# A change to a kernel

A Trainium2 kernel in raw Bass. Each change is traced through the code before it is run; then its result is given, and at the end why.

## The inputs

From the reference program:

~~~python
kernel_name = 'mk_hybrid_d1_jaxref_r8_90fca9'
~~~

The reference program's inputs, by name, type and shape:

~~~text
L0_attn_a_x: float32 [4, 1024, 128]
L0_attn_a_omega_proj_w: float32 [2016, 128]
L0_attn_a_omega_proj_b: float32 [2016]
L0_attn_a_omega_out_w: float32 [128, 64]
L0_attn_a_omega_out_b: float32 [128]
L0_attn_a_vq_proj_in_w: float32 [64, 128]
L0_attn_a_vq_proj_in_b: float32 [64]
L0_attn_a_vq_proj_out_w: float32 [128, 64]
L0_attn_a_vq_proj_out_b: float32 [128]
L0_attn_a_codebook: float32 [32, 64]
L0_attn_a_omega_mix: float32 []
L0_attn_a_vq_mix: float32 []
L0_attn_a_norm_w: float32 [128]
L0_attn_b_Wq: float32 [16, 8, 128]
L0_attn_b_bq: float32 [16, 8]
L0_attn_b_Wk: float32 [16, 8, 128]
L0_attn_b_bk: float32 [16, 8]
L0_attn_b_Wv: float32 [16, 8, 128]
L0_attn_b_bv: float32 [16, 8]
L0_attn_b_Wo: float32 [128, 128]
L0_attn_b_bo: float32 [128]
L0_ffn_router_w: float32 [8, 128]
L0_ffn_w1: float32 [8, 128, 256]
L0_ffn_w2: float32 [8, 256, 128]
~~~

## The kernel

This version passes the check below. Parts that the changes do not touch are left out, as marked.

~~~python
from contextlib import ExitStack
import concourse.bass as bass
from concourse import mybir
ALU = mybir.AluOpType
ACT = mybir.ActivationFunctionType
AX = mybir.AxisListType
F32 = mybir.dt.float32
F32R = mybir.dt.float32r
I32 = mybir.dt.int32
U32 = mybir.dt.uint32
P = 128
B, L, D = 4, 1024, 128
TPB = L // P
# ... lines 14 to 19 stand in the diff
CH = HID // P
H, DH = 16, 8
HG = 4
NG = H // HG
RB = 32
STEPS = 2 * TPB
BSTEPS = NG * STEPS
LN_EPS, RMS_EPS, NORM_EPS = 1e-5, 1e-6, 1e-12
RSQRT_MAGIC = 1597463007.0
OMEGA_HALF = OD * OD // 2
C_ID, C_NMQ, C_NMK, C_IOTA, C_ONE, C_END = 0, 128, 129, 130, 162, 163
def ds(start, n):
    return bass.ds(start, n)
# ... lines 33 to 46 left out
def hybrid_layer(nc, a, out):
    ctx = ExitStack()
    with ctx:
        def sb(name, shape, dt=F32):
            return ctx.enter_context(nc.sbuf_tensor(name, shape, dt))
        def ps(name, shape, dt=F32):
            return ctx.enter_context(nc.psum_tensor(name, shape, dt))
        def sem(name):
            return ctx.enter_context(nc.semaphore(name))
        x = sb("x", [P, B * TPB * D])
        hTh = sb("hTh", [P, 4 * BLK], F32R)
        hTl = sb("hTl", [P, 4 * BLK], F32R)
        w1h = sb("w1h", [P, E * HID], F32R)
        w1l = sb("w1l", [P, E * HID], F32R)
        w2s = sb("w2s", [P, E * CH, D])
        Km = sb("Km", [P, NG, HG, L], F32R)
        Q = sb("Q", [P, NG, L], F32R)
        PB = sb("PB", [P, 2, HG, BLK])
        SC = sb("SC", [P, 4096])
        VH = sb("VH", [P, 2048])
        Vg = sb("Vg", [P, 2, TPB, HG, RB])
        Kst = sb("Kst", [P, BLK], F32R)
        tr = sb("tr", [P, BLK], F32R)
# ... lines 70 to 74 left out
        woT = sb("woT", [P, D])
# ... lines 76 to 80 left out
        nwb = sb("nwb", [P, D])
        cbb = sb("cbb", [P, D])
        small = sb("small", [P, 64])
        ones = sb("ones", [1, P])
        wexp = sb("wexp", [P, TPK * E])
        hb = sb("hb", [P, TPK, D])
        ident = cst[:, C_ID:C_ID + P]
# ... lines 88 to 91 left out
        hTa = PB[:].rearrange("p a j n -> p (a j n)")
        w_om = SC[:]
        ob = SC[:, 0:1024].rearrange("p (t c) -> p t c", c=P)
        oT2 = SC[:, 1024:2048]
        MX = SC[:, 2048:2560].rearrange("p (t c) -> p t c", c=P)
        accS = SC[:, 2560:3072]
# ... lines 98 to 115 stand in the diff
        lg = sb("lg", [P, TPK, E])
        m8 = sb("m8", [P, TPK, 8])
        ix = sb("ix", [P, TPK, 8], U32)
        ixf = sb("ixf", [P, TPK, 2])
        dd = sb("dd", [P, TPK])
# ... lines 121 to 128 left out
        Ub = vgf[0:OD, 1024:1280].rearrange("p (b j) -> p b j", b=B)
        Nn = SC[0:OD, 2560:2816].rearrange("p (b j) -> p b j", b=B)
        Wout = vgf[0:OD, 1280:1408]
        Wouth = vgf[0:OD, 1408:1536]
        Mg = SC[:, 1536:2048].rearrange("p (b d) -> p b d", b=B)
        wpi = vgf[:, 1536:1600]
        wpo = vgf[0:VD, 1600:1728]
        code = vgf[0:VC, 1728:1792]
        coden = vgf[0:VC, 1792:1856]
        bpb = vgf[0:B, 1856:1920]
        crow = SC[0:1, 2048:2560].rearrange("p (b d) -> p b d", b=B)
        row = lgT[0:1, :].rearrange("p (k d) -> p k d", k=4)
        cbrow = vgf[0:1, 1920:2048]
# ... lines 142 to 148 left out
        ssn = sb("ssn", [VC, 2])
# ... lines 150 to 158 left out
        bvc = sb("bvc", [P, 1])
        mix = small[:, 0:1]
        vqm = small[:, 1:2]
        six = ps("six", [P, 6, BLK])
        big, s1 = six[:, 0:4], six[:, 4:6]
        se = six[:, 0:2]
        sm = six[:, 2:6].rearrange("p (r a) n -> p r (a n)", a=2)
        acc = ps("acc", [P, BLK])
        misc = ps("misc", [P, BLK])
        S = {n: sem(n) for n in (
            "x0_loaded", "x1_loaded", "x2_loaded", "x3_loaded", "cst_loaded", "w1_loaded", "w2_loaded",
            "wom_loaded", "vq_loaded", "attw_loaded", "wqk_loaded", "ub_loaded", "bu_loaded",
            "dve_step", "h_ready", "lnt_done", "ht_ready", "hlo_ready",
            "w1_split", "rw_split", "wqk_split", "km_zeroed", "pool_zeroed", "fills_done",
            "hm_ready", "vqp_done", "par_done", "par_taken", "ubt_done", "nn_ready", "om_done", "om_taken",
            "cn_ready", "cnt_done", "cnt_taken", "vsc_done", "oh_ready", "oht_done", "oht_taken", "code_done",
            "vq_ready", "crow_done", "crow_ready", "mg_ready", "cb_ready", "cbr_done", "cbr_taken", "cbb_done",
            "cbb_ready", "a2_done", "a2_sq", "t_ready", "x1_ready",
            "router_done", "lgt_stored", "lg_done", "lg_taken", "d_ready", "ed_ready",
            "hid_done", "relu_done", "sqv_done", "sqa_done", "y_done", "comb_done",
            "s2_done", "s1_done", "pv_done", "exp_done", "max_done", "acc_stored",
            "qkp_done", "qkp_taken", "qk_split", "km_stored", "mx_ready", "mxt_done", "q_shifted",
            "ot_done", "o_normed", "obt_done", "obt_stored", "wo_done", "x_added", "x_biased",
            "v_done", "v_stored", "vg_ready", "out_stored", "mx_zeroed")}
        G_ = S.__getitem__
        x_loaded = [G_(f"x{b}_loaded") for b in range(B)]
# ... lines 185 to 190 stand in the diff
            for b in range(B):
                sp.dma_start(x[:, b * L:(b + 1) * L], xv[:, b, :]).then_inc(x_loaded[b], 16)
                if b == 0:
                    sp.dma_start(cst[:], a["cst"]).then_inc(G_("cst_loaded"), 16)
            sp.dma_start(w1f.rearrange("p (e h) -> p e h", e=E),
                         a["w1"].rearrange("e d h -> d e h")).then_inc(G_("w1_loaded"), 16)
            sp.dma_start(w_om, a["w_om"]).then_inc(G_("wom_loaded"), 16)
            for dst, src in ((Wout, a["woutT"]), (wpi, a["wpiT"]), (wpo, a["wpoT"]), (code, a["cb"]),
                             (row[0:1, 0, :], a["bpo"]), (row[0:1, 1, :], a["bout"]), (row[0:1, 2, :], a["bo"]),
                             (bpc[:], a["bpi"].rearrange("a n -> n a")), (bpb, a["bpi"].broadcast_to([B, VD])),
                             (mix, a["mix"].broadcast_to([P, 1])), (vqm, a["vqm"].broadcast_to([P, 1])),
                             (nwb[:], a["nw"].broadcast_to([P, D])), (bvc[:], a["bv"].rearrange("a n -> n a"))):
                sp.dma_start(dst, src).then_inc(G_("vq_loaded"), 16)
            for dst, src in ((wqf[:, 0:NG * P], a["wqs"]), (wqf[:, NG * P:2 * NG * P], a["wks"]),
                             (rwf[:], a["rwT"])):
                sp.dma_start(dst, src).then_inc(G_("wqk_loaded"), 16)
# ... lines 207 to 225 stand in the diff
                    for j in range(HG):
                        sp.dma_start(Km[RB * j:RB * (j + 1), g, j, half * BLK:(half + 1) * BLK].bitcast(F32),
                                     Kst[RB * j:RB * (j + 1), :].bitcast(F32)).then_inc(G_("km_stored"), 16)
            sp.wait_ge(G_("km_zeroed"), 1)
            spread_keys(0, 0)
            spread_keys(1, 1)
            with sp.Fori(0, B - 1) as b:
# ... lines 233 to 237 left out
            with sp.Fori(0, B) as b:
                for u in range(2):
                    sp.wait_ge(G_("comb_done"), E * (NBLK + 2 * b + u + 1))
                    sp.dma_start(ov[:, ds(b, 1), u, :], x[:, ds(b * L + u * BLK, BLK)]
                                 .rearrange("p (o n) -> p o n", o=1)).then_inc(G_("out_stored"), 16)
            sp.wait_ge(G_("out_stored"), 16 * NBLK)
        @block.gpsimd
        def _(pl):
            pl.memset(ones[0:1, :], 1.0).then_inc(G_("fills_done"), 1)
# ... lines 247 to 250 left out
            pl.tensor_tensor(w1l[:], w1f, w1h[:].bitcast(F32), ALU.subtract).then_inc(G_("w1_split"), 1)
            pl.wait_ge(G_("wqk_loaded"), 48)
            pl.tensor_copy(rwh[:], rwf[:]).then_inc(G_("rw_split"), 1)
            pl.wait_ge(G_("rw_split"), 1)
            pl.tensor_tensor(rwl[:], rwf[:], rwh[:].bitcast(F32), ALU.subtract).then_inc(G_("rw_split"), 1)
# ... lines 256 to 258 left out
            def residual_add(n):
                pl.wait_ge(G_("t_ready"), n + 1)
                pl.tensor_tensor(x[:, n * BLK:(n + 1) * BLK], x[:, n * BLK:(n + 1) * BLK], tA[:, n % 2, :],
                                 ALU.add).then_inc(G_("x1_ready"), 1)
            for n in range(NBLK):
                residual_add(n)
            def low_part(kind, n):
                m = NBLK * (kind - 1) + n + 1
                pl.wait_ge(G_("ht_ready"), ln_count(kind, n))
                pl.tensor_tensor(hTl[:, ds((n % 4) * BLK, BLK)], hf_block(n), hTh[:, ds((n % 4) * BLK, BLK)]
                                 .bitcast(F32), ALU.subtract).then_inc(G_("hlo_ready"), 1)
                return m
            def hf_block(n):
                return VH[:, ds(1024 + (n % 2) * BLK, BLK)]
# ... lines 273 to 275 left out
            for s, (hi, lo) in enumerate(((wqh, wql), (wkh, wkl))):
                pl.tensor_copy(hi[:], wq4[:, s]).then_inc(G_("wqk_split"), 1)
                pl.wait_ge(G_("wqk_split"), 2 * s + 1)
                pl.tensor_tensor(lo[:], wq4[:, s], hi[:].bitcast(F32), ALU.subtract).then_inc(G_("wqk_split"), 1)
# ... lines 280 to 284 left out
            with pl.Fori(2, NBLK) as n:
                low_part(1, n)
            def bias_block(n):
                pl.wait_ge(G_("h_ready"), ln_count(2, n))
                xb = x[:, ds(n * BLK, BLK)].rearrange("p (t c) -> p t c", c=D)
                pl.tensor_tensor(xb, xb, cbb[:].rearrange("p (o c) -> p o c", o=1).broadcast_to([P, TPK, D]),
                                 ALU.add).then_inc(G_("x_biased"), 1)
            def group_values(g):
                v = Vst.rearrange("p (t h d) -> p t h d", t=TPB, d=DH)[:, :, HG * g:HG * (g + 1), :]
                pl.tensor_tensor(Vg[:, g % 2, :, :, 0:DH], v, one.broadcast_to([P, TPB, HG, DH]), ALU.mult).then_inc(G_("vg_ready"), 1)
# ... lines 295 to 299 left out
            pl.wait_ge(G_("cbb_ready"), 1)
# ... lines 301 to 319 left out
            attention_batch(B - 1, True)
            low_part(3, 0)
            with pl.Fori(1, NBLK) as n:
                low_part(3, n)
        @block.scalar
# ... lines 325 to 331 stand in the diff
                if n:
                    act.wait_ge(G_("a2_sq"), n)
                for i in range(TPK):
                    ins = act.activation(sqA[:, i * D:(i + 1) * D], big[:, n % 4, i * P:(i + 1) * P], ACT.Square,
                                         accum_out=ssq[:, n * TPK + i:n * TPK + i + 1])
                ins.then_inc(G_("a2_sq"), 1)
            def ht_out(kind, n, guard=None):
                act.wait_ge(G_("lnt_done"), ln_count(kind, n))
                if guard is not None:
                    act.wait_ge(*guard)
                act.activation(VH[:, ds(1024 + (n % 2) * BLK, BLK)], misc[:], ACT.Copy)
                act.activation(hTh[:, ds((n % 4) * BLK, BLK)], misc[:], ACT.Copy).then_inc(G_("ht_ready"), 1)
            def lo_free(kind, n):
                return G_("hlo_ready"), NBLK * (kind - 1) + n - 1
            def experts_block(f, n, last, beside=None):
                N = NBLK * f + n
                act.wait_ge(G_("router_done"), N + 1)
                act.activation(lgT[:], s1[0:E, 0, :], ACT.Copy).then_inc(G_("lgt_stored"), 1)
                for e in range(E):
                    for c in range(CH):
                        q = CH * e + c
                        act.wait_ge(G_("hid_done"), CH * E * N + q + 1)
                        if c == 0 and not (f == 0 and n_is(n, 0) and e < 2):
                            act.wait_ge(G_("sqv_done"), E * N + e - 1)
                        act.activation(relu_b[:, q % 4, :], big[:, q % 2, :], ACT.Relu
                                       ).then_inc(G_("relu_done"), 1)
                    act.wait_ge(G_("relu_done"), CH * E * N + CH * e + 2)
                    if not (f == 0 and n_is(n, 0) and e < 2):
                        act.wait_ge(G_("y_done"), E * N + e - 1)
                    act.activation(sq_b[:, 2 * (e % 2) + 1, :], relu_b[:, (CH * e + 1) % 4, :], ACT.Square
# ... lines 362 to 369 left out
            def n_is(n, v):
                return isinstance(n, int) and n == v
            def experts(f):
                kind = 2 * f + 1
                if f == 0:
                    act.wait_ge(G_("par_done"), 8)
                    act.wait_ge(G_("ub_loaded"), 32 * B)
                    ht_out(kind, 0)
                experts_block(f, 0, False, attention_end if f else None)
                with act.Fori(1, NBLK - 1) as n:
                    experts_block(f, n, False)
                experts_block(f, NBLK - 1, True, None if f else attention_start)
            def attention_start(e):
                if e == 0:
                    act.wait_ge(G_("attw_loaded"), 64)
                    act.activation(bqs, bqk[:, 0:NG], ACT.Copy, scale=DH ** -0.5).then_inc(G_("cb_ready"), 1)
# ... lines 386 to 393 left out
            def proj_out(count, task, g):
                act.wait_ge(G_("qkp_done"), count + task + 1)
                if not (isinstance(count, int) and count + task < 1):
# ... lines 397 to 399 left out
                act.activation(qf[:, task % 2, :], misc[:], ACT.Identity, bias=bias, scale=scale)
                act.activation(tr[:], misc[:], ACT.Identity, bias=bias, scale=scale
                               ).then_inc(G_("qkp_taken"), 1)
            def v_out(count, r):
                act.wait_ge(G_("v_done"), count + r + 1)
                act.activation(Vst[:, r * BLK:(r + 1) * BLK], misc[:], ACT.Copy).then_inc(G_("v_stored"), 1)
# ... lines 406 to 412 left out
            def output_rows(b, r):
                act.wait_ge(G_("obt_done"), 2 * b + r + 1)
                act.activation(oT2[:, r * BLK:(r + 1) * BLK], misc[:], ACT.Copy).then_inc(G_("obt_stored"), 1)
            def attention_batch(b, first, last):
                for k in range(BSTEPS):
                    g, kk = divmod(k, STEPS)
                    for j in range(HG):
                        act.wait_ge(G_("s2_done"), HG * (BSTEPS * b + k) + j + 1)
                        if j == 0 and not (first and k < 2):
                            act.wait_ge(G_("pv_done"), BSTEPS * b + k - 1)
                        act.activation(PB[:, k % 2, j, :], se[:, j % 2, :], ACT.Exp).then_inc(G_("exp_done"), 1)
                    if kk in (0, 8) and k > 0:
                        acc_out(b, k // 8 - 1, first)
                    if k == 0 and not first:
                        acc_out(b - 1, 7)
                    if k in (3, 8) and not first:
# ... lines 429 to 435 left out
                    if not last and g in (0, 1) and kk == 14:
                        ht_out(2, 2 * b + 2 + g, (G_("hlo_ready"), NBLK + 2 * b + 1 + g))
                    if last and g == 3 and kk == 9:
                        ht_out(3, 0, (G_("v_done"), 2 * B))
            def acc_out(b, i, first=False):
                act.wait_ge(G_("pv_done"), BSTEPS * b + 8 * (i + 1))
                if not (first and i == 0):
                    act.wait_ge(G_("ot_done"), 8 * b + i)
                act.activation(accS, acc[:], ACT.Copy).then_inc(G_("acc_stored"), 1)
# ... lines 445 to 451 left out
        def _(dve):
            link = Chain(dve, G_("dve_step"))
            def rsqrt(v, y, t):
                yi = y.bitcast(I32)
                link(dve.tensor_scalar(yi, v.bitcast(I32), 1, None, ALU.arith_shift_right))
                link(dve.tensor_scalar(yi, yi, -1.0, RSQRT_MAGIC, ALU.mult, ALU.add))
                for _ in range(3):
# ... lines 459 to 504 stand in the diff
            link(dve.tensor_tensor(v4n[:], v4[:], v4[:], ALU.mult))
            link(dve.reduce_sum(ssn[0:B, 1:2], v4n[:], AX.X))
            rsqrt(ssn[:], rsn[:], ntn[:])
# ... lines 508 to 536 stand in the diff
            for s in range(3):
                dve.wait_ge(G_("om_done"), s + 1)
                z = acc[0:OD, :].rearrange("p (b d) -> p b d", b=B)
                y = Mg[0:OD]
                if s == 0:
                    dve.scalar_tensor_tensor(out=y, in0=z, scalar=1.0 / 6.0, in1=over_b(Wouth.rearrange(
                        "p (o d) -> p o d", o=1)), op0=ALU.mult, op1=ALU.add).then_inc(G_("om_taken"), 1)
                elif s == 1:
                    dve.tensor_tensor(y, z, over_b(Wout.rearrange("p (o d) -> p o d", o=1)), ALU.add
# ... lines 546 to 573 stand in the diff
                if not (f == 0 and n_is(n, 0) and e == 0):
                    dve.wait_ge(G_("comb_done"), E * N + e)
                for i in range(TPK):
                    xt = x[:, ds(n * BLK + i * D, D)]
                    ins = dve.scalar_tensor_tensor(out=xt, in0=big[:, 2 + e % 2, i * D:(i + 1) * D],
                                                   scalar=wexp[:, i * E + e:i * E + e + 1], in1=xt,
                                                   op0=ALU.mult, op1=ALU.add)
                ins.then_inc(G_("comb_done"), 1)
            def top_two(N):
                dve.wait_ge(G_("lg_done"), N + 1)
                dve.tensor_copy(lg[:], s1[:, 1, 0:TPK * E].rearrange("p (t e) -> p t e", e=E)
# ... lines 585 to 590 left out
                dve.tensor_tensor(dd[:], m8[:, :, 1], m8[:, :, 0], ALU.subtract).then_inc(G_("d_ready"), 1)
# ... lines 592 to 595 left out
            def expert_weights(N):
                dve.wait_ge(G_("ed_ready"), N + 1)
                link(dve.tensor_scalar(eds[:], ed[:], 1.0, None, ALU.add))
                link(dve.reciprocal(pr[:, 0, :], eds[:]))
                link(dve.tensor_tensor(pr[:, 1, :], ed[:], pr[:, 0, :], ALU.mult))
                io = iota[:, 0:E].rearrange("p (o e) -> p o e", o=1).broadcast_to([P, TPK, E])
                for s, w in enumerate((wa, wb)):
                    ins = dve.tensor_tensor(w[:], io, ixf[:, :, s:s + 1].broadcast_to([P, TPK, E]), ALU.is_equal)
                link(ins)
                for s, w in enumerate((wa, wb)):
                    ins = dve.tensor_tensor(w[:], w[:], pr[:, s, :].rearrange("p (t o) -> p t o", o=1)
                                            .broadcast_to([P, TPK, E]), ALU.mult)
                link(ins)
                link(dve.tensor_tensor(wexp[:], wa[:].rearrange("p t e -> p (t e)"),
                                       wb[:].rearrange("p t e -> p (t e)"), ALU.add))
            def experts_block(f, n, last, beside=None):
                N = NBLK * f + n
                for e in range(E):
                    dve.wait_ge(G_("relu_done"), CH * E * N + CH * e + 1)
                    if not (f == 0 and n_is(n, 0) and e < 2):
                        dve.wait_ge(G_("y_done"), E * N + e - 1)
                    rl = relu_b[:, (CH * e) % 4, :]
                    dve.tensor_tensor(sq_b[:, 2 * (e % 2), :], rl, rl, ALU.mult).then_inc(G_("sqv_done"), 1)
                    if e == 0 and not n_is(n, 0):
# ... lines 620 to 624 left out
                        add_expert(f, n, 0)
                    if e >= 2:
                        add_expert(f, n, e - 1)
                    if not last and e == 3:
                        if f == 0:
# ... lines 630 to 644 stand in the diff
                    experts_block(f, n, False)
                    link.leave(NBLK - 2, FFN_CHAIN)
                experts_block(f, NBLK - 1, True, None if f else attention_start)
                add_expert(f, NBLK - 1, E - 1)
            def attention_start(e):
                if e == 0:
                    layer_norm(2, 0)
# ... lines 652 to 658 stand in the diff
                    split_out(0, 1, 0)
                elif e == 7:
                    split_out(0, 2, 0)
            def attention_end(e):
                if e == 0:
# ... lines 664 to 666 left out
            def split_out(count, task, g):
                dve.wait_ge(G_("qkp_taken"), count + task + 1)
                u = task // 2
                if task % 2:
                    dst, mask = Q[:, g, u * BLK:(u + 1) * BLK], nmq
                else:
                    dst, mask = Kst[:], nmk
                    if not (isinstance(count, int) and count + task == 0):
                        dve.wait_ge(G_("km_stored"), count * 32 + u * 64)
                dve.scalar_tensor_tensor(out=dst, in0=tr[:].bitcast(F32), scalar=mask, in1=qf[:, task % 2, :],
                                         op0=ALU.mult, op1=ALU.add).then_inc(G_("qk_split"), 1)
            def maxima(count, kk):
                for i in range(2):
                    t, j = kk // 2, 2 * (kk % 2) + i
                    dve.wait_ge(G_("s1_done"), count + 2 * kk + i + 1)
                    dve.reduce_max(mxp[:, t, j:j + 1], sm[:, i, :], AX.X).then_inc(G_("max_done"), 1)
            def minus_max(count, half):
# ... lines 684 to 686 left out
                link(dve.tensor_scalar(mh[:, :, :, 24].bitcast(F32R), mq, -1.0, None, ALU.mult))
                dve.scalar_tensor_tensor(out=mh[:, :, :, 25], in0=mq, scalar=-1.0, in1=mh[:, :, :, 24],
                                         op0=ALU.mult, op1=ALU.subtract).then_inc(G_("mx_ready"), 1)
            def shift_queries(count, g, half):
                dve.wait_ge(G_("mxt_done"), count + half + 1)
                qh = Q[:, g, half * BLK:(half + 1) * BLK]
                dve.tensor_tensor(qh, misc[:], qh.bitcast(F32), ALU.add).then_inc(G_("q_shifted"), 1)
            def normalise(b, i):
                g, u = i // 2, i % 2
                dve.wait_ge(G_("ot_done"), 8 * b + i + 1)
                o4 = misc[:].rearrange("p (t j r) -> p t j r", t=TPK, r=RB)
                link(dve.reciprocal(rc[:], o4[:, :, :, DH]))
                dst = ob[:, TPK * u:TPK * (u + 1), HG * DH * g:HG * DH * (g + 1)]
                dve.tensor_tensor(dst.rearrange("p t (j d) -> p t j d", d=DH), o4[:, :, :, 0:DH],
                                  rc[:].rearrange("p t (j o) -> p t j o", o=1).broadcast_to([P, TPK, HG, DH]),
                                  ALU.mult).then_inc(G_("o_normed"), 1)
# ... lines 703 to 714 left out
            def add_output(b, r):
                dve.wait_ge(G_("wo_done"), 2 * b + r + 1)
                dve.wait_ge(G_("x_biased"), 2 * b + r + 1)
                xb = x[:, ds(b * L + r * BLK, BLK)]
                dve.tensor_tensor(xb, misc[:], xb, ALU.add).then_inc(G_("x_added"), 1)
            def attention_batch(b, first, last):
                for k in range(BSTEPS):
# ... lines 722 to 724 left out
                    if k == 1 and not first:
# ... lines 726 to 730 left out
                    if k in (9, 10) and not first:
# ... lines 732 to 741 left out
                        minus_max(2 * STEPS * nxt, 0)
                    if kk == 15 and more:
                        minus_max(2 * STEPS * nxt, 1)
                    if not last and g in (0, 1):
                        n = 2 * b + 2 + g
# ... lines 747 to 753 stand in the diff
                        layer_norm(3, 0)
            attention_batch(0, True, False)
            with dve.Fori(1, B - 1) as b:
                link.enter(b - 1, ATT_CHAIN)
                attention_batch(b, False, False)
# ... lines 759 to 762 left out
        def _(pe):
            def ln_transpose(kind, n):
                pe.wait_ge(G_("h_ready"), ln_count(kind, n))
                for i in range(TPK):
                    ins = pe.transpose(misc[:, i * P:(i + 1) * P], hb[:, i, :], ident)
# ... lines 768 to 791 stand in the diff
            pe.matmul(s1[0:VD, 1, 160:160 + B], code, ohT[:], start=True, stop=True).then_inc(G_("code_done"), 1)
            pe.wait_ge(G_("vq_ready"), 1)
            for b in range(B):
                ins = pe.matmul(s1[0:1, 0, b * D:(b + 1) * D], vqT[:, b:b + 1], wpo, start=True, stop=True)
            ins.then_inc(G_("crow_done"), 1)
            pe.wait_ge(G_("ub_loaded"), 32 * B)
            pe.wait_ge(G_("ht_ready"), NBLK)
            for b in range(B):
                ins = pe.transpose(misc[0:OD, b * OD:(b + 1) * OD], Ub[:, b, :], ident[0:OD, 0:OD])
            ins.then_inc(G_("ubt_done"), 1)
            pe.wait_ge(G_("nn_ready"), 1)
            for s in range(3):
                if s:
                    pe.wait_ge(G_("om_taken"), s)
                for b in range(B):
# ... lines 807 to 818 stand in the diff
                    pe.wait_ge(G_("t_ready"), n - 3)
                for i in range(TPK):
                    T = n * TPK + i
                    pe.matmul(big[:, n % 4, i * D:(i + 1) * D], hTa[:, T * P:(T + 1) * P], Mg[:, n // 2, :],
                              start=True, stop=False)
                    ins = pe.matmul(big[:, n % 4, i * D:(i + 1) * D], ones[0:1, :], crow[0:1, n // 2, :],
                                    start=False, stop=True)
                ins.then_inc(G_("a2_done"), 1)
            def n_is(n, v):
                return isinstance(n, int) and n == v
            def three(dst, wh, wl, hoff, width=BLK):
                hh, hl = hTh[:, ds(hoff, width)], hTl[:, ds(hoff, width)]
                pe.matmul(dst, wh, hh, start=True, stop=False)
                pe.matmul(dst, wl, hh, start=False, stop=False)
                return pe.matmul(dst, wh, hl, start=False, stop=True)
            def expert_out(N, e):
                pe.wait_ge(G_("sqv_done"), E * N + e + 1)
                pe.wait_ge(G_("sqa_done"), E * N + e + 1)
                if not (n_is(N, 0) and e < 2):
                    pe.wait_ge(G_("comb_done"), E * N + e - 1)
                for i in range(TPK):
                    for c in range(CH):
                        ins = pe.matmul(big[:, 2 + e % 2, i * D:(i + 1) * D],
                                        sq_b[:, 2 * (e % 2) + c, i * P:(i + 1) * P], w2s[:, CH * e + c, :],
                                        start=(c == 0), stop=(c == CH - 1))
                ins.then_inc(G_("y_done"), 1)
            def experts_block(f, n, last, beside=None):
                N = NBLK * f + n
                hoff = (n % 4) * BLK
                pe.wait_ge(G_("hlo_ready"), 2 * NBLK * f + n + 1)
                three(s1[0:E, 0, :], rwh[:], rwl[:], hoff).then_inc(G_("router_done"), 1)
                for e in range(E):
                    if e == 1:
                        pe.wait_ge(G_("lgt_stored"), N + 1)
                        if not n_is(N, 0):
                            pe.wait_ge(G_("lg_taken"), N)
                    for c in range(CH):
                        q = CH * e + c
                        if not (n_is(N, 0) and q < 2):
                            pe.wait_ge(G_("relu_done"), CH * E * N + q - 1)
                        w = slice(q * P, (q + 1) * P)
                        three(big[:, q % 2, :], w1h[:, w], w1l[:, w], hoff).then_inc(G_("hid_done"), 1)
                    if e == 0 and not n_is(n, 0):
                        expert_out(N - 1, E - 1)
                    if e == 1:
                        for i in range(TPK):
                            ins = pe.transpose(s1[:, 1, i * E:(i + 1) * E], lgT[:, i * P:(i + 1) * P],
                                               ident[0:E, 0:E])
# ... lines 867 to 869 left out
                    if e == 6 and not last:
                        pe.wait_ge(G_("ht_ready"), ln_count(2 * f + 1, n))
                        ln_transpose(2 * f + 1, n + 1)
                    if beside:
                        beside(e)
            def experts(f):
                if f == 0:
                    pe.wait_ge(G_("rw_split"), 2)
                    pe.wait_ge(G_("w1_split"), 2)
                    pe.wait_ge(G_("w2_loaded"), 16)
                    ln_transpose(1, 0)
                experts_block(f, 0, False, attention_end if f else None)
                with pe.Fori(1, NBLK - 1) as n:
                    experts_block(f, n, False)
                experts_block(f, NBLK - 1, True, None if f else attention_start)
                expert_out(NBLK * f + NBLK - 1, E - 1)
            def attention_start(e):
                if e == 0:
                    pe.wait_ge(G_("wqk_split"), 4)
                    ln_transpose(2, 0)
                elif e == 2:
                    pe.wait_ge(G_("hlo_ready"), NBLK + 1)
# ... lines 892 to 895 left out
                elif e == 4:
                    pe.wait_ge(G_("qkp_taken"), 2)
                    ln_transpose(2, 1)
                elif e == 6:
                    pe.wait_ge(G_("hlo_ready"), NBLK + 2)
# ... lines 901 to 920 left out
            def project(count, task, g, b):
                wh, wl = ((wkh, wkl), (wqh, wql))[task % 2]
                three(misc[:], wh[:, g, :], wl[:, g, :], (b % 2) * 2 * BLK + (task // 2) * BLK
                      ).then_inc(G_("qkp_done"), 1)
            def values(r):
                for i in range(TPK):
                    ins = pe.matmul(misc[:, i * P:(i + 1) * P], hf[:, r, i * P:(i + 1) * P], wvT[:],
                                    start=True, stop=True)
                ins.then_inc(G_("v_done"), 1)
            def first_pass(count, g, kk, i):
                t, j = kk // 2, 2 * (kk % 2) + i
                if not (isinstance(count, int) and count == 0 and kk == 0):
                    pe.wait_ge(G_("max_done"), count + 2 * kk + i - 1)
                for th in range(2):
                    ins = pe.matmul(sm[:, i, th * BLK:(th + 1) * BLK], Q[:, g, t * P:(t + 1) * P],
                                    Km[:, g, j, th * BLK:(th + 1) * BLK], start=True, stop=True)
                ins.then_inc(G_("s1_done"), 1)
            def turn_maxima(count, half):
                pe.wait_ge(G_("mx_ready"), count + half + 1)
                for i in range(TPK):
                    ins = pe.transpose(misc[:, i * P:(i + 1) * P], MX[:, i, :], ident)
                ins.then_inc(G_("mxt_done"), 1)
            def turn_output(b, i):
                pe.wait_ge(G_("acc_stored"), 8 * b + i + 1)
                for t in range(TPK):
                    ins = pe.transpose(misc[:, t * P:(t + 1) * P], accS[:, t * P:(t + 1) * P], ident)
# ... lines 947 to 951 left out
            pe.wait_ge(G_("comb_done"), E * NBLK)
# ... lines 953 to 971 left out
            def output_transpose(b, r):
                for t in range(TPK):
                    ins = pe.transpose(misc[:, t * P:(t + 1) * P], ob[:, TPK * r + t, :], ident)
                ins.then_inc(G_("obt_done"), 1)
            def output_times_wo(b, r):
                if r == 0:
                    pe.wait_ge(G_("obt_stored"), 2 * b + 2)
                for t in range(TPK):
                    c = (TPK * r + t) * P
                    ins = pe.matmul(misc[:, t * P:(t + 1) * P], oT2[:, c:c + P], woT[:], start=True, stop=True)
                ins.then_inc(G_("wo_done"), 1)
            def attention_batch(b, first, last):
                prev = None if first else (G_("o_normed"), 8 * b - 1)
                for k in range(BSTEPS):
# ... lines 986 to 989 left out
                    def second_pass(j):
                        if not (first and k == 0 and j < 2):
                            pe.wait_ge(G_("exp_done"), HG * (BSTEPS * b + k) + j - 1)
                        pe.matmul(se[:, j % 2, :], Km[:, g, j, t * P:(t + 1) * P],
                                  Q[:, g, u * BLK:(u + 1) * BLK], start=True, stop=True
# ... lines 995 to 1020 left out
                    if kk in (4, 5, 6, 7) and not (last and g >= 2):
                        if g == 2 and kk == 4:
                            pe.wait_ge(G_("hlo_ready"), NBLK + 2 * b + 4)
# ... lines 1024 to 1114 left out
~~~

## The check

Each version is built for the chip and then run in the instruction-level simulator with its race detector on. The run must end, and the outputs must be finite and agree with the reference within bounds. A version can fail by a data race, a semaphore race, a deadlock, NaN or inf, wrong values, a read of memory that it has not written, or a refusal by the build. The simulator fills memory that was never written with NaN and refuses most reads of bytes that still belong to an earlier tile. The race detector takes semaphore waits and drains, with what follows from them, as order. Queue order serves between TensorE's matmuls and transposes, except in the row-tile case below; on another engine it does not order a compute instruction's write after an earlier compute instruction's read, whatever the distance. It also counts as data races, when nothing orders them, two engines on one PSUM bank and 32-partition quadrant, reads included; two matmuls from different row tiles of one tiling mode into one bank and quadrant; and two Pool instructions in which different Q7 cores both read or both write the same 16 partitions, the cores being counted from each operand's start partition. A wait on an engine's compute instruction covers its earlier compute instructions. Most reads of SBUF or PSUM bytes last written under another tensor's name are refused, padding included.

## Change 1, to the kernel above

~~~diff
--- before.py
+++ after.py
@@ -14,6 +14,8 @@
 BLK = 512
 NBLK = B * L // BLK
 TPK = BLK // P
+LNA = 4
+RMA = 2
 OD = 64
 VD, VC = 64, 32
 E, HID = 8, 256
@@ -98,18 +100,19 @@
         qf = SC[:, 3072:4096].rearrange("p (u n) -> p u n", u=2)
         tA = SC[:, 0:1024].rearrange("p (u n) -> p u n", u=2)
         sqA = SC[:, 1024:1536]
+        w2f = w2s[:].rearrange("p k d -> p (k d)")
+        hbA = w2f.rearrange("p (r t d) -> p r t d", r=LNA, d=D)
+        par_buf = (VH[:], w2f)
         Vst = VH[:, 0:1024]
         hf = VH[:, 1024:2048].rearrange("p (u n) -> p u n", u=2)
         w1f = VH[:]
         wqf = Vg[:].rearrange("p a t j r -> p (a t j r)")[:, 0:2 * NG * P]
-        st = sb("st", [P, TPK, 6])
-        mv = sb("mv", [P, TPK, 2])
-        ve = sb("ve", [P, TPK])
-        rs = sb("rs", [P, TPK])
-        nt = sb("nt", [P, TPK])
+        st = sb("st", [P, LNA * TPK, 6])
+        mv = sb("mv", [P, LNA * TPK, 2])
+        ve = sb("ve", [P, LNA * TPK])
+        rs = sb("rs", [P, LNA * TPK])
+        nt = sb("nt", [P, LNA * TPK])
         ssq = sb("ssq", [P, NBLK * TPK])
-        ve2 = sb("ve2", [P, TPK])
-        rs2 = sb("rs2", [P, TPK])
         hsum = sb("hsum", [P, NBLK])
         hm = sb("hm", [P, B])
         lgT = sb("lgT", [E, BLK])
@@ -185,6 +188,8 @@
         block = ctx.enter_context(nc.Block())
         def ln_count(kind, n):
             return NBLK * kind + n + 1
+        def bank_a1(n):
+            return misc[:] if n % 2 == 0 else acc[:]
         @block.sync
         def _(sp):
             xv = a["x"].rearrange("b (p i) d -> p b (i d)", p=P)
@@ -207,19 +212,21 @@
             for dst, src in ((wvT[:], a["wvT"]), (woT[:], a["woT"]), (bqk[:, 0:NG], a["bqs"]),
                              (bqk[:, NG:2 * NG], a["bks"])):
                 sp.dma_start(dst, src).then_inc(G_("attw_loaded"), 16)
-            sp.dma_start(w2s[:], a["w2"].rearrange("e (c h) d -> h (e c) d", c=CH)).then_inc(G_("w2_loaded"), 16)
             for hv in range(2):
                 if hv == 0:
                     sp.wait_ge(G_("w1_split"), 2)
                 else:
-                    sp.wait_ge(G_("ub_loaded"), 16 * B)
-                sp.dma_start(VH[32:32 + B, :], a["b_om"][:, hv * OMEGA_HALF:(hv + 1) * OMEGA_HALF]
+                    sp.wait_ge(G_("lnt_done"), NBLK)
+                sp.dma_start(par_buf[hv][32:32 + B, :], a["b_om"][:, hv * OMEGA_HALF:(hv + 1) * OMEGA_HALF]
                              .broadcast_to([B, OMEGA_HALF])).then_inc(G_("bu_loaded"), 16)
+            for hv in range(2):
                 sp.wait_ge(G_("par_taken"), 4 * (hv + 1))
                 for b in range(B):
                     sp.dma_start(Ub[hv * 32:(hv + 1) * 32, b, :],
-                                 VH[b:b + 1, :].rearrange("o (i j) -> o i j", j=OD)
+                                 par_buf[hv][b:b + 1, :].rearrange("o (i j) -> o i j", j=OD)
                                  ).then_inc(G_("ub_loaded"), 16)
+            sp.wait_ge(G_("ub_loaded"), 32 * B)
+            sp.dma_start(w2s[:], a["w2"].rearrange("e (c h) d -> h (e c) d", c=CH)).then_inc(G_("w2_loaded"), 16)
             def spread_keys(done, g):
                 for half in range(2):
                     sp.wait_ge(G_("qk_split"), 4 * done + 2 * half + 1)
@@ -325,7 +332,7 @@
         def _(act):
             for n in range(NBLK):
                 act.wait_ge(G_("lnt_done"), ln_count(0, n))
-                act.activation(hTa[:, n * BLK:(n + 1) * BLK], misc[:], ACT.Copy,
+                act.activation(hTa[:, n * BLK:(n + 1) * BLK], bank_a1(n), ACT.Copy,
                                accum_out=hsum[:, n:n + 1]).then_inc(G_("ht_ready"), 1)
             for n in range(NBLK):
                 act.wait_ge(G_("a2_done"), n + 1)
@@ -459,46 +466,67 @@
                     link(dve.tensor_tensor(t, y, y, ALU.mult))
                     link(dve.scalar_tensor_tensor(out=t, in0=t, scalar=-0.5, in1=v, op0=ALU.mult, op1=ALU.mult))
                     link(dve.scalar_tensor_tensor(out=y, in0=t, scalar=1.5, in1=y, op0=ALU.add, op1=ALU.mult))
-            def ln_stats(n):
-                for i in range(TPK):
+            def ln_stats(n, tiles=TPK):
+                for i in range(tiles):
                     ins = dve.bn_stats(st[:, i, :], x[:, ds(n * BLK + i * D, D)])
                 link(ins)
                 dve.memset(pad[:], 0.0)
-                for i in range(TPK):
+                for i in range(tiles):
                     ins = dve.bn_aggr(mv[:, i, :], st[:, i, :])
                 link(ins)
-                link(dve.tensor_scalar(ve[:], mv[:, :, 1], LN_EPS, None, ALU.add))
-            def ln_norm(kind, n, first=False):
-                if not first:
+                link(dve.tensor_scalar(ve[:, 0:tiles], mv[:, 0:tiles, 1], LN_EPS, None, ALU.add))
+            def ln_rsqrt(tiles=TPK):
+                rsqrt(ve[:, 0:tiles], rs[:, 0:tiles], nt[:, 0:tiles])
+            def ln_apply(n, dst, k):
+                for i in range(TPK):
+                    c = k * TPK + i
+                    ins = dve.tensor_scalar(dst[:, i, :], x[:, ds(n * BLK + i * D, D)], mv[:, c, 0:1],
+                                            rs[:, c:c + 1], ALU.subtract, ALU.mult)
+                ins.then_inc(G_("h_ready"), 1)
+            def ln_norm(kind, n):
+                if not (kind == 1 and n_is(n, 0)):
                     dve.wait_ge(G_("lnt_done"), ln_count(kind, n) - 1)
-                for i in range(TPK):
-                    ins = dve.tensor_scalar(hb[:, i, :], x[:, ds(n * BLK + i * D, D)], mv[:, i, 0:1],
-                                            rs[:, i:i + 1], ALU.subtract, ALU.mult)
-                ins.then_inc(G_("h_ready"), 1)
-            def layer_norm(kind, n, first=False):
+                ln_apply(n, hb, 0)
+            def layer_norm(kind, n):
                 ln_stats(n)
-                rsqrt(ve[:], rs[:], nt[:])
-                ln_norm(kind, n, first)
-            for n in range(NBLK):
-                if n % 2 == 0:
-                    dve.wait_ge(x_loaded[n // 2], 16)
-                layer_norm(0, n, first=(n == 0))
+                ln_rsqrt()
+                ln_norm(kind, n)
+            def n_is(n, v):
+                return isinstance(n, int) and n == v
+            def over_b(ap):
+                return ap.broadcast_to([ap.shape[0], B, D])
+            for n in range(0, NBLK, LNA):
+                for b in range(n // 2, (n + LNA) // 2):
+                    dve.wait_ge(x_loaded[b], 16)
+                ln_stats(n, LNA * TPK)
+                ln_rsqrt(LNA * TPK)
+                for k in range(LNA):
+                    if n:
+                        dve.wait_ge(G_("lnt_done"), n + k - LNA + 1)
+                    ln_apply(n + k, hbA[:, k], k)
+                if n == 0:
+                    dve.wait_ge(G_("vq_loaded"), 13 * 16)
+                    link(dve.tensor_tensor(coden, code, code, ALU.mult))
+                    link(dve.memset(ssn[:], 1.0))
+                    link(dve.reduce_sum(ssn[:, 0:1], coden, AX.X))
+                    link(dve.tensor_scalar(row[0:1, 3, :], row[0:1, 1, :], mix[0:1, :], None, ALU.mult))
+                    link(dve.tensor_scalar(Wouth, Wout, 0.5, None, ALU.mult))
+                    dve.wait_ge(G_("cbr_done"), 1)
+                    dve.tensor_tensor(cbrow, s1[0:1, 1, 256:256 + D], row[0:1, 2, :], ALU.add
+                                      ).then_inc(G_("cbr_taken"), 1)
+            dve.wait_ge(G_("cbb_done"), 1)
+            dve.tensor_copy(cbb[:], s1[:, 0, 0:D]).then_inc(G_("cbb_ready"), 1)
             dve.wait_ge(G_("ht_ready"), NBLK)
             dve.wait_ge(G_("cst_loaded"), 16)
-            dve.wait_ge(G_("vq_loaded"), 13 * 16)
             hs2 = hsum[:].rearrange("p (b u) -> p b u", u=2)
             link(dve.tensor_tensor(hm[:], hs2[:, :, 0], hs2[:, :, 1], ALU.add))
             dve.tensor_scalar(hm[:], hm[:], 1.0 / L, None, ALU.mult).then_inc(G_("hm_ready"), 1)
-            for c in range(8):
-                if c % 4 == 0:
-                    dve.wait_ge(G_("bu_loaded"), 16 * (c // 4 + 1))
+            def omega_params(c):
+                dve.wait_ge(G_("bu_loaded"), 16 * (c // 4 + 1))
                 dve.wait_ge(G_("par_done"), c + 1)
-                cols = slice((c % 4) * BLK, (c % 4 + 1) * BLK)
-                dve.tensor_tensor(VH[0:B, cols], big[0:B, c % 4, :], VH[32:32 + B, cols], ALU.add
+                buf, cols = par_buf[c // 4], slice((c % 4) * BLK, (c % 4 + 1) * BLK)
+                dve.tensor_tensor(buf[0:B, cols], big[0:B, c % 4, :], buf[32:32 + B, cols], ALU.add
                                   ).then_inc(G_("par_taken"), 1)
-            link(dve.tensor_tensor(coden, code, code, ALU.mult))
-            link(dve.memset(ssn[:], 1.0))
-            link(dve.reduce_sum(ssn[:, 0:1], coden, AX.X))
             dve.wait_ge(G_("vqp_done"), 1)
             link(dve.tensor_tensor(v4[:], s1[0:B, 0, 64:128], bpb, ALU.add))
             link(dve.tensor_scalar(vT[:], s1[0:VD, 0, 0:B], bpc[:, 0:1], None, ALU.add))
@@ -508,29 +536,33 @@
             link(dve.tensor_scalar(rsn[:], rsn[:], 1.0 / NORM_EPS, None, ALU.min))
             dve.tensor_scalar(coden, code, rsn[:, 0:1], None, ALU.mult)
             dve.tensor_scalar(v4n[:], v4[:], rsn[0:B, 1:2], None, ALU.mult).then_inc(G_("cn_ready"), 1)
+            for c in range(4):
+                omega_params(c)
             dve.wait_ge(G_("cnt_done"), 1)
             dve.tensor_copy(cnT[:], s1[0:VD, 1, 0:VC])
             dve.tensor_copy(vnT[:], s1[0:VD, 1, VC:VC + B]).then_inc(G_("cnt_taken"), 1)
+            omega_params(4)
+            omega_params(5)
             dve.wait_ge(G_("vsc_done"), 1)
             link(dve.tensor_copy(sc4[:], s1[0:B, 1, 64:64 + VC]))
             link(dve.max(m84[:], sc4[:]))
             link(dve.max_index(ix4[:], m84[:], sc4[:]))
             link(dve.tensor_copy(if4[:], ix4[:, 0:1]))
             dve.tensor_scalar(oh[:], iota[0:B, :], if4[:, 0:1], None, ALU.is_equal).then_inc(G_("oh_ready"), 1)
+            omega_params(6)
+            omega_params(7)
             dve.wait_ge(G_("oht_done"), 1)
             dve.tensor_copy(ohT[:], s1[0:VC, 1, 128:128 + B]).then_inc(G_("oht_taken"), 1)
             dve.wait_ge(G_("code_done"), 1)
             link(dve.tensor_tensor(vqT[:], s1[0:VD, 1, 160:160 + B], vT[:], ALU.subtract))
             dve.tensor_tensor(vqT[:], vqT[:], vT[:], ALU.add).then_inc(G_("vq_ready"), 1)
-            link(dve.tensor_scalar(row[0:1, 3, :], row[0:1, 1, :], mix[0:1, :], None, ALU.mult))
             dve.wait_ge(G_("crow_done"), 1)
-            def over_b(ap):
-                return ap.broadcast_to([ap.shape[0], B, D])
             link(dve.tensor_tensor(crow, s1[0:1, 0, :].rearrange("p (b d) -> p b d", b=B),
                                    over_b(row[0:1, 0:1, :]), ALU.add))
             dve.scalar_tensor_tensor(out=crow, in0=crow, scalar=vqm[0:1, :], in1=over_b(row[0:1, 3:4, :]),
                                      op0=ALU.mult, op1=ALU.add).then_inc(G_("crow_ready"), 1)
-            link(dve.tensor_scalar(Wouth, Wout, 0.5, None, ALU.mult))
+            idb = ident.rearrange("p (o d) -> p o d", o=1)
+            dve.tensor_copy(Mg[OD:P], over_b(idb[OD:P]))
             dve.wait_ge(G_("ubt_done"), 1)
             dve.tensor_tensor(Nn[:], misc[0:OD, 0:B * OD].rearrange("p (b j) -> p b j", b=B), Ub,
                               ALU.subtract).then_inc(G_("nn_ready"), 1)
@@ -546,28 +578,26 @@
                                       ).then_inc(G_("om_taken"), 1)
                 else:
                     link(dve.tensor_tensor(y, z, over_b(Wout.rearrange("p (o d) -> p o d", o=1)), ALU.add))
-            idb = ident.rearrange("p (o d) -> p o d", o=1)
-            dve.tensor_copy(Mg[OD:P], over_b(idb[OD:P]))
             dve.scalar_tensor_tensor(out=Mg[0:OD], in0=Mg[0:OD], scalar=mix[0:OD, :], in1=over_b(idb[0:OD]),
                                      op0=ALU.mult, op1=ALU.add).then_inc(G_("mg_ready"), 1)
-            dve.wait_ge(G_("cbr_done"), 1)
-            dve.tensor_tensor(cbrow, s1[0:1, 1, 256:256 + D], row[0:1, 2, :], ALU.add
-                              ).then_inc(G_("cbr_taken"), 1)
-            dve.wait_ge(G_("cbb_done"), 1)
-            dve.tensor_copy(cbb[:], s1[:, 0, 0:D]).then_inc(G_("cbb_ready"), 1)
-            for n in range(NBLK):
-                dve.wait_ge(G_("a2_sq"), n + 1)
-                link(dve.tensor_scalar(ve2[:], ssq[:, n * TPK:(n + 1) * TPK], 1.0 / D, RMS_EPS, ALU.mult, ALU.add))
-                rsqrt(ve2[:], rs2[:], nt[:])
-                if n >= 2:
-                    dve.wait_ge(G_("x1_ready"), n - 1)
-                for i in range(TPK):
-                    ins = dve.scalar_tensor_tensor(out=tA[:, n % 2, i * D:(i + 1) * D],
-                                                   in0=big[:, n % 4, i * D:(i + 1) * D], scalar=rs2[:, i:i + 1],
-                                                   in1=nwb[:], op0=ALU.mult, op1=ALU.mult)
-                ins.then_inc(G_("t_ready"), 1)
-            def n_is(n, v):
-                return isinstance(n, int) and n == v
+            for n in range(0, NBLK, RMA):
+                if n == NBLK - RMA:
+                    dve.wait_ge(G_("x1_ready"), 1)
+                    layer_norm(1, 0)
+                tiles = RMA * TPK
+                dve.wait_ge(G_("a2_sq"), n + RMA)
+                link(dve.tensor_scalar(ve[:, 0:tiles], ssq[:, n * TPK:n * TPK + tiles], 1.0 / D, RMS_EPS,
+                                       ALU.mult, ALU.add))
+                ln_rsqrt(tiles)
+                for k in range(RMA):
+                    if n + k >= 2:
+                        dve.wait_ge(G_("x1_ready"), n + k - 1)
+                    for i in range(TPK):
+                        c = k * TPK + i
+                        ins = dve.scalar_tensor_tensor(out=tA[:, k, i * D:(i + 1) * D],
+                                                       in0=big[:, (n + k) % 4, i * D:(i + 1) * D],
+                                                       scalar=rs[:, c:c + 1], in1=nwb[:], op0=ALU.mult, op1=ALU.mult)
+                    ins.then_inc(G_("t_ready"), 1)
             def add_expert(f, n, e):
                 N = NBLK * f + n
                 dve.wait_ge(G_("y_done"), E * N + e + 1)
@@ -630,15 +660,12 @@
                             dve.wait_ge(G_("x1_ready"), NBLK)
                         ln_stats(n + 1)
                     if not last and e == 4:
-                        rsqrt(ve[:], rs[:], nt[:])
+                        ln_rsqrt()
                     if not last and e == 5:
                         ln_norm(2 * f + 1, n + 1)
                     if beside:
                         beside(e)
             def experts(f):
-                if f == 0:
-                    dve.wait_ge(G_("x1_ready"), 1)
-                    layer_norm(1, 0)
                 experts_block(f, 0, False, attention_end if f else None)
                 with dve.Fori(1, NBLK - 1) as n:
                     link.enter(n - 1, FFN_CHAIN)
@@ -652,7 +679,7 @@
                 elif e == 2:
                     ln_stats(1)
                 elif e == 3:
-                    rsqrt(ve[:], rs[:], nt[:])
+                    ln_rsqrt()
                     ln_norm(2, 1)
                     split_out(0, 0, 0)
                 elif e == 4:
@@ -747,7 +774,7 @@
                         if kk == 8:
                             ln_stats(n)
                         if kk == 10:
-                            rsqrt(ve[:], rs[:], nt[:])
+                            ln_rsqrt()
                         if kk == 12:
                             ln_norm(2, n)
                     if last and g == 3 and kk == 4:
@@ -768,24 +795,40 @@
                 ins.then_inc(G_("lnt_done"), 1)
             pe.wait_ge(G_("cst_loaded"), 16)
             for n in range(NBLK):
-                if n:
-                    pe.wait_ge(G_("ht_ready"), n)
-                ln_transpose(0, n)
+                if n >= 2:
+                    pe.wait_ge(G_("ht_ready"), n - 1)
+                pe.wait_ge(G_("h_ready"), n + 1)
+                for i in range(TPK):
+                    ins = pe.transpose(bank_a1(n)[:, i * P:(i + 1) * P], hbA[:, n % LNA, i, :], ident)
+                ins.then_inc(G_("lnt_done"), 1)
+                if n == LNA - 1:
+                    pe.wait_ge(G_("attw_loaded"), 64)
+                    pe.wait_ge(G_("vq_loaded"), 13 * 16)
+                    pe.matmul(s1[0:1, 1, 256:256 + D], bvc[:], woT[:], start=True, stop=True
+                              ).then_inc(G_("cbr_done"), 1)
+                    pe.wait_ge(G_("cbr_taken"), 1)
+                    pe.wait_ge(G_("fills_done"), 1)
+                    pe.matmul(s1[:, 0, 0:D], ones[0:1, :], cbrow, start=True, stop=True).then_inc(G_("cbb_done"), 1)
             pe.wait_ge(G_("hm_ready"), 1)
-            pe.wait_ge(G_("vq_loaded"), 13 * 16)
             pe.matmul(s1[0:VD, 0, 0:B], wpi, hm[:], start=True, stop=True)
             pe.matmul(s1[0:B, 0, 64:128], hm[:], wpi, start=True, stop=True).then_inc(G_("vqp_done"), 1)
             pe.wait_ge(G_("wom_loaded"), 16)
-            for c in range(8):
+            def omega_params(c):
                 if c >= 4:
                     pe.wait_ge(G_("par_taken"), c - 3)
                 pe.matmul(big[0:B, c % 4, :], hm[:], w_om[:, c * BLK:(c + 1) * BLK], start=True, stop=True
                           ).then_inc(G_("par_done"), 1)
+            for c in range(4):
+                omega_params(c)
             pe.wait_ge(G_("cn_ready"), 1)
             pe.transpose(s1[0:VD, 1, 0:VC], coden, ident[0:VC, 0:VC])
             pe.transpose(s1[0:VD, 1, VC:VC + B], v4n[:], ident[0:B, 0:B]).then_inc(G_("cnt_done"), 1)
+            omega_params(4)
+            omega_params(5)
             pe.wait_ge(G_("cnt_taken"), 1)
             pe.matmul(s1[0:B, 1, 64:64 + VC], vnT[:], cnT[:], start=True, stop=True).then_inc(G_("vsc_done"), 1)
+            omega_params(6)
+            omega_params(7)
             pe.wait_ge(G_("oh_ready"), 1)
             pe.transpose(s1[0:VC, 1, 128:128 + B], oh[:], ident[0:B, 0:B]).then_inc(G_("oht_done"), 1)
             pe.wait_ge(G_("oht_taken"), 1)
@@ -807,12 +850,7 @@
                     ins = pe.matmul(acc[0:OD, b * D:(b + 1) * D], Nn[:, b, :], Wout if s == 0 else Mg[0:OD, b, :],
                                     start=True, stop=True)
                 ins.then_inc(G_("om_done"), 1)
-            pe.wait_ge(G_("attw_loaded"), 64)
-            pe.matmul(s1[0:1, 1, 256:256 + D], bvc[:], woT[:], start=True, stop=True).then_inc(G_("cbr_done"), 1)
-            pe.wait_ge(G_("cbr_taken"), 1)
             pe.wait_ge(G_("crow_ready"), 1)
-            pe.wait_ge(G_("fills_done"), 1)
-            pe.matmul(s1[:, 0, 0:D], ones[0:1, :], cbrow, start=True, stop=True).then_inc(G_("cbb_done"), 1)
             pe.wait_ge(G_("mg_ready"), 1)
             for n in range(NBLK):
                 if n >= 4:
~~~

### Trace

1. The diff, hunk by hunk.
- Constants: `LNA = 4`, `RMA = 2`.
- `w2f`, `hbA` and `par_buf` are new views of `w2s` and `VH`. `st`, `mv`, `ve`, `rs`, `nt` grow to 16 tiles; `ve2` and `rs2` go.
- `bank_a1(n)` alternates PSUM banks `misc` and `acc`.
- Sync queue: the second `b_om` load goes into `w2f` after `lnt_done`; the `w2s` load moves behind `ub_loaded`. Semaphores `bu_loaded`, `par_taken`, `ub_loaded`, `w2_loaded`.
- ScalarE: the first LN copy reads `bank_a1(n)`.
- VectorE: LN in batches of four blocks, `cbrow`/`cbb` work early, `omega_params` interleaved, RMS in pairs, `layer_norm(1, 0)` inside the RMS loop.
- VectorE helpers: `rsqrt(...)` becomes `ln_rsqrt()`.
- TensorE: two-bank transposes, the cbr/cbb matmuls at `n == LNA - 1`, `omega_params` interleaved, old cbr/cbb lines removed.

2. Shapes. `w2s` is 16 x 128 = 2048 columns; `hbA` is 4 x 4 x 128 = 2048. `par_buf[1]` needs `OMEGA_HALF` = 64*64/2 = 2048 columns. All fit, and each view keeps the tensor's name. Added statistics are some hundreds of bytes per partition.

3. LN batching. For n=0, VectorE waits `x_loaded[0]` and `[1]`, covering blocks 0..3, takes 16 tiles and writes `hbA[:, 0..3]`, raising `h_ready` to 4. For n=4, k=0 it waits `lnt_done` 1, so block 0's slot has been read by TensorE; k=3 waits 4. Does rewriting `mv` and `rs` race with the previous `ln_apply`? The `link(ins)` after the new `bn_stats` waits on a later VectorE instruction, which covers the earlier ones. Closed.

4. Two-bank transposes. n=2 waits `ht_ready` 1: block 0 has left `misc`. n=7 waits 6: block 5 has left `acc`. ScalarE waits `lnt_done` n+1 before reading. The next uses of these banks follow `ht_ready` 8 directly or through `hm_ready`. No bank conflict.

5. The early cbr work. TensorE at n=3 has `h_ready` 4, then waits `attw_loaded` 64 and `vq_loaded` 208. Both sets of loads are queued before the sync queue's `w1_split` wait. It raises `cbr_done`; VectorE, after its four blocks, waits for that and raises `cbr_taken`; TensorE then writes `s1[:, 0, 0:D]`. VectorE's second batch needs only `lnt_done` 1..4, already raised. The `cbb` copy precedes `hm_ready`, which TensorE awaits before writing bank 4 again. No cycle and no overwrite.

6. Sync queue. The printed lines are:
`sp.wait_ge(G_("w1_split"), 2)` then load A into `VH[32:36]`, `.then_inc(G_("bu_loaded"), 16)`;
`sp.wait_ge(G_("lnt_done"), NBLK)` then load B into `w2f[32:36]`, `.then_inc(G_("bu_loaded"), 16)`.
Load B's destination is free: all eight transposes have read `hbA`. The `w2s` load waits `ub_loaded` 128, so the Ub copies have read `w2f`. The data order for these buffers is sound.

7. Does the count on `bu_loaded` still identify load A? VectorE's `omega_params(c)` does `dve.wait_ge(G_("bu_loaded"), 16 * (c // 4 + 1))`: 16 for c=0..3, 32 for c=4..7. Previously load B came behind `sp.wait_ge(G_("ub_loaded"), 16 * B)`, which needed `par_taken` 4, which needed VectorE past its wait for 16. Load B could then not be in flight at that wait. The new gate is `lnt_done` 8, raised by TensorE transposes that depend on x, LN and ScalarE copies only. Nothing in that chain waits for load A.

8. Could an order come from elsewhere? The sync queue itself never waits for `bu_loaded`. The first consumer of load A is VectorE's `omega_params(0)`, placed after its `ht_ready` 8 wait, hence after all eight transposes. So load B may be issued before VectorE reaches that wait, with load A unfinished. The Trainium skill (DMA: Bandwidth & Descriptors) states that completion is not FIFO per issuing engine, and that two in-flight DMAs sharing one semaphore let an intermediate threshold pass with the other's increments. The wait for 16 can thus be met by load B, or by a mixture, while `VH[32:36]` is unwritten. This is a wait that different increments can meet.

9. Do constants in the passing code contradict this? `vq_loaded` is awaited only at 13*16, `wqk_loaded` at 48, `attw_loaded` at 64; x uses four separate semaphores. `km_stored` has intermediate waits, but `Kst` reuse gates each group of copies behind the former. None printed is an ungated partial count. `ub_loaded` now has eight copies, but its printed waits are all for 128, the full total. The fault stays confined to `bu_loaded`.

10. Omega interleaving. TensorE runs c=0..3, waits `cn_ready`, transposes, then c=4 waits `par_taken` 1. VectorE raises `cn_ready` before its c=0..3, so no cycle. c=5 waits 2, c=7 waits 4, so each bank of `big` is emptied before reuse. c=6,7 on TensorE precede its `oh_ready` wait; VectorE raises `oh_ready` before its own c=6. Closed.

11. `dve.tensor_copy(Mg[OD:P], ...)` now runs before `ubt_done`. `Mg` overlays `w_om` columns 1536:2048, but VectorE has already waited `par_done` 8, so every `w_om` read has finished.

12. RMS pairs. n=0 waits `a2_sq` 2; TensorE's block 4 waits `t_ready` 1. n=2 waits `a2_sq` 4, then `x1_ready` 1 and 2 before rewriting `tA`. At n=6, `layer_norm(1, 0)` waits `x1_ready` 1 and writes `hb`, not used earlier since kind 0 uses `hbA`; `h_ready` reaches 9 = `ln_count(1, 0)`. Sharing `ve`/`rs` is ordered by the links. Closed.

13. Weighing. Buffers, banks and progress close. The one open place is `bu_loaded`: two loads on one semaphore with a wait for the first 16, and no order between load A's completion and load B's issue. It is met before any later data use, at VectorE's `omega_params(0)`. Whether timing favours load A does not matter to a detector that asks what is ordered. The forecast is a semaphore race.

Verdict before the run: it fails with a semaphore race (chance of passing: 13 in 100).

### Result

The version failed with a semaphore race.

~~~text
SemaphoreRace: DVE (I-4267) waits for semaphore $112 bu_loaded >= 16, which can be met by SP (I-80) (incremented it to 16) and also by SP (I-82) (incremented it to 32): on hardware the wait may pass after either.
~~~

## Trying a fix

Steps 7 and 8 found this fault: DVE's wait for `bu_loaded` 16 can be met by SP I-80 (load A) or I-82 (load B). The sync queue must see load A's full 16 before issuing load B; both gates and both buffers stay as the change made them.

~~~diff
--- before.py
+++ after.py
@@ -218,4 +218,5 @@
                 else:
                     sp.wait_ge(G_("lnt_done"), NBLK)
+                    sp.wait_ge(G_("bu_loaded"), 16)
                 sp.dma_start(par_buf[hv][32:32 + B, :], a["b_om"][:, hv * OMEGA_HALF:(hv + 1) * OMEGA_HALF]
                              .broadcast_to([B, OMEGA_HALF])).then_inc(G_("bu_loaded"), 16)
~~~

Before load B is issued only load A can raise `bu_loaded`, so the new wait proves all of its 16, and load B's increments come after those that VectorE counts. Load A needs only `w1_split`, already awaited on the sync queue, so no cycle arises. The total of 32 is unchanged and no space is added. The remaining risk is a second fault hidden behind this one, perhaps in left-out lines; the printed waits on banks and buffers close. Chance of passing: 88 in 100.

The patched version passed the check.

The pass confirms that ordering load B after load A's full count cures the fault; the patched version was not run on a chip. The patch gives up the overlap of the two loads and keeps the early gate and both buffers. "must see load A's full 16" is too strong: a semaphore for each load, with `omega_params` waiting for 16 on its own, would also do.

## Why change 1 failed

With two DMAs in flight on one semaphore, an intermediate count can pass before the earlier one has landed, as the Trainium skill's page on DMA bandwidth and descriptors states. Before the change `sp.wait_ge(G_("ub_loaded"), 16 * B)` protected these lines, since it needed VectorE past its first wait. A chip could go wrong too, reading `VH[32:36]` before `b_om` landed; not run.

The trace in hindsight. Steps 7 and 8 decided it, and the result bears out step 13: timing that favours load A does not matter to the check. Step 7 is wrong that the transposes depend on x, LN and ScalarE copies only. TensorE also waits for `cst_loaded` before them, and between blocks 3 and 4 for `attw_loaded`, `vq_loaded`, `cbr_taken` and `fills_done`. None of these waits for load A, so its conclusion stands. Step 5 says that VectorE's second batch needs only `lnt_done` 1..4; it also waits for `x_loaded[2]` and `x_loaded[3]`, which closes no cycle. Step 9 speaks of printed waits only; some waits are left out. The patched version has the same batching, banks and RMS pairing, and its pass agrees with the conclusions of steps 3 to 6 and 10 to 12 for the check.

To carry over. When a change lets a second DMA issue earlier on a semaphore whose waits use an intermediate count, check that its increments are still ordered after that wait, or after the increments that the wait counts.
